# A change to a kernel

A Trainium2 kernel in Tile. Each change is traced through the code before it is run; then its result is given, and at the end why.

## The inputs

The reference program's inputs, by name, type and shape:

~~~text
x: float32 [64, 32, 256]
itok_B_1_198: int32 [64]
itok_B_0_7: int32 [64]
itok_B_0_6: int32 [64]
itok_B_0_15: int32 [64]
L0_cond_weights: float32 [200, 32, 32]
L0_attn_Wq: float32 [2048, 256]
L0_attn_Wk: float32 [2048, 256]
L0_attn_Wv: float32 [2048, 256]
L0_attn_Wg: float32 [2048, 256]
L0_attn_Wo: float32 [256, 2048]
L0_attn_Ws1: float32 [16, 256]
L0_attn_Ws2: float32 [1024, 16]
L0_attn_bs2: float32 [1024]
L0_attn_g_norm_weight: float32 [128]
L0_cond2_Wg: float32 [256, 1024]
L0_cond2_Wu: float32 [256, 1024]
L0_cond2_Wd: float32 [1024, 256]
L0_cond2_Ag: float32 [8, 256, 16]
L0_cond2_Bg: float32 [8, 16, 1024]
L0_cond2_Au: float32 [8, 256, 16]
L0_cond2_Bu: float32 [8, 16, 1024]
L0_cond2_Ad: float32 [8, 1024, 16]
L0_cond2_Bd: float32 [8, 16, 256]
L0_ffn_w1: float32 [682, 256]
L0_ffn_w3: float32 [682, 256]
L0_ffn_w2: float32 [256, 682]
L1_cond_W: float32 [256, 256]
L1_cond_A: float32 [8, 16, 256]
L1_cond_Bm: float32 [8, 256, 16]
L1_cond_scalings: float32 [8]
L1_attn_W_qkv: float32 [256, 768]
L1_attn_b_qkv: float32 [768]
L1_attn_W_dense: float32 [256, 256]
L1_attn_b_dense: float32 [256]
L1_cond2_W: float32 [16, 256, 256]
L1_cond2_b: float32 [16, 256]
L1_ffn_w_gate_up: float32 [1408, 256]
L1_ffn_w_down: float32 [256, 704]
~~~

## The kernel

This version passes the check below. Parts that the changes do not touch are left out, as marked.

~~~python
from contextlib import ExitStack
import numpy as np
import concourse.bass as bass
import concourse.tile as tile
from concourse import mybir
from concourse._compat import with_exitstack
F32 = mybir.dt.float32
I32 = mybir.dt.int32
AF = mybir.ActivationFunctionType
ALU = mybir.AluOpType
AX = mybir.AxisListType
P = 128
B = 64
T = 32
D = 256
NG = 16
ROUND = 12582912.0
_CONST = {}
_NCONST = 0
for _name, _n in (
    ("ident", 128), ("tri", 128), ("pair", 64), ("pair_scaled", 64), ("cos", 32), ("sin", 32), ("cos4", 4),
    ("sin4", 4), ("causal", 32), ("blk4", 4), ("adapter", 1), ("p_mod32", 1), ("p", 1),
# ... lines 23 to 26 left out
_IDX = {"cond_tok": (0, 16), "lora": (16, 80), "lora2": (80, 144), "expert": (144, 208), "expert_tok": (208, 224)}
def _constants():
# ... lines 29 to 31 left out
    def put(name, a):
        lo, hi = _CONST[name]
        c[:, lo:hi] = np.asarray(a, f).reshape(P, hi - lo)
    same = p[:, None] // T == p[None, :] // T
    tri = (same & (p[:, None] <= p[None, :])).astype(f)
    put("ident", np.eye(P))
    put("tri", tri)
    pair = tri[:64, :64]
    put("pair", np.concatenate([pair, pair], 0))
    put("pair_scaled", np.concatenate([pair, pair], 0) * f(128 ** -0.5))
    t = np.arange(T, dtype=f)
    inv = f(1.0) / f(10000.0) ** (np.arange(0, 128, 2, dtype=f) / f(128))
# ... lines 44 to 56 left out
    put("head2", (p[:, None] // 16 % 2 == np.arange(2)[None, :]))
    return c
@with_exitstack
def mk_kernel(
# ... lines 61 to 69 left out
):
    nc = tc.nc
    MULT, ADD, SUB, MAX, MIN = ALU.mult, ALU.add, ALU.subtract, ALU.max, ALU.min
    keep = ctx.enter_context(tc.tile_pool(name="keep", bufs=1))
    psum = ctx.enter_context(tc.tile_pool(name="psum", bufs=8, space=bass.MemoryType.PSUM))
    def bank():
        return psum.tile([P, 512], F32, tag="ps", name="ps")
    ct = keep.tile([P, _NCONST], F32, tag="ct", name="ct")
    nc.sync.dma_start(out=ct, in_=consts)
    it = keep.tile([P, 224], I32, tag="it", name="it")
    nc.sync.dma_start(out=it, in_=idxs)
    def const(name):
        lo, hi = _CONST[name]
        return ct[:, lo:hi]
    ident = const("ident")
    xq = []
    for q in range(8):
        t = keep.tile([P, 2, D], F32, tag=f"x{q}", name=f"x{q}")
# ... lines 88 to 92 left out
    scal = keep.tile([P, 1], F32, tag="scal", name="scal")
    nc.sync.dma_start(out=scal, in_=lscal)
    gnwt = keep.tile([P, 1], F32, tag="gnwt", name="gnwt")
    nc.sync.dma_start(out=gnwt, in_=gnw)
    ones = keep.tile([P, P], F32, tag="ones", name="ones")
    nc.gpsimd.memset(ones, 1.0)
    mhalf = keep.tile([P, 8], F32, tag="mhalf", name="mhalf")
    nc.gpsimd.memset(mhalf, -0.5)
    itf = keep.tile([P, 224], F32, tag="itf", name="itf")
    nc.vector.tensor_copy(itf, it)
    def idx(name, of=itf):
        lo, hi = _IDX[name]
        return of[:, lo:hi]
    cidx = keep.tile([P, NG], I32, tag="cidx", name="cidx")
    nc.vector.tensor_scalar(cidx, idx("cond_tok"), 32.0, const("p_mod32"), MULT, ADD)
    eidx = keep.tile([P, B], I32, tag="eidx", name="eidx")
    nc.vector.tensor_scalar(eidx, idx("expert"), 128.0, const("p"), MULT, ADD)
    m7 = keep.tile([P, B], F32, tag="m7", name="m7")
    nc.vector.tensor_scalar(m7, idx("lora"), const("adapter"), None, ALU.is_equal)
    m6 = keep.tile([P, B], F32, tag="m6", name="m6")
    nc.vector.tensor_scalar(m6, idx("lora2"), const("adapter"), scal, ALU.is_equal, MULT)
    slots = ctx.enter_context(tc.tile_pool(name="slots", bufs=10))
    def slot(name, shape):
        return slots.tile(shape, F32, tag="slot", name=name)
    kept = ctx.enter_context(tc.tile_pool(name="kept", bufs=1))
    f1 = kept.tile([P, 2, 768], F32, tag="f1", name="f1")
    f3 = kept.tile([P, 2, 768], F32, tag="f3", name="f3")
    f2w = kept.tile([P, 6, D], F32, tag="f2w", name="f2w")
    f13 = kept.tile([P, 2, P], F32, tag="f13", name="f13")
    guT = kept.tile([P, 2, 1408], F32, tag="guT", name="guT")
    dnT = kept.tile([P, 6, D], F32, tag="dnT", name="dnT")
    def largest(s, r, v):
        nc.vector.tensor_reduce(s, v, AX.X, MAX, apply_absolute_value=True)
        nc.vector.tensor_scalar(s, s, 1.0 / 127.0, 1e-8, MULT, MAX)
        nc.vector.reciprocal(r, s)
    def rounded(v, s, r):
        nc.vector.tensor_scalar(v, v, r, ROUND, MULT, ADD)
        nc.vector.tensor_scalar(v, v, ROUND, 127.0, SUB, MIN)
        nc.vector.tensor_scalar(v, v, -127.0, s, MAX, MULT)
    def prepare(pool):
        for t, src in ((f1, f1T), (f3, f3T), (f2w, f2T)):
            nc.scalar.dma_start(out=t, in_=src.rearrange("(c p) f -> p c f", p=P))
        nc.gpsimd.memset(dnT[:64, 5, :], 0.0)
        rows = [(wgu[k * P : (k + 1) * P, :], D) for k in range(11)]
        rows += [(wdown[k * P : (k + 1) * P, :], 704) for k in range(2)]
        tiles = {}
        def load_row(k):
            if k < len(rows):
                src, n = rows[k]
                t = pool.tile([P, n], F32, tag=f"row{n}", name=f"row{n}")
                nc.scalar.dma_start(out=t, in_=src)
                tiles[k] = t
        for t in (f1, f3, f2w):
            flat = t.rearrange("p c f -> p (c f)")
            part = pool.tile([P, 1], F32, tag="part", name="part")
            yield
            nc.vector.tensor_reduce(part, flat, AX.X, ADD, apply_absolute_value=True)
            yield
            ps = bank()
            nc.tensor.matmul(ps[:, :1], lhsT=ones, rhs=part, start=True, stop=True)
            s = pool.tile([P, 1], F32, tag="tsc", name="tsc")
            nc.vector.tensor_scalar(s, ps[:, :1], 1.0 / (682 * 256), None, MULT)
            r = pool.tile([P, 1], F32, tag="trc", name="trc")
            nc.vector.reciprocal(r, s)
            for lo in (0, 768):
                v = flat[:, lo : lo + 768]
# ... lines 159 to 163 left out
        for i, t in enumerate((f1, f3)):
            nc.gpsimd.tensor_copy(f13[:, :, i * 64 : (i + 1) * 64], t[:, :, 640:704])
        load_row(0)
        load_row(1)
        for k, (_, n) in enumerate(rows):
            t = tiles.pop(k)
            s = pool.tile([P, 1], F32, tag="qs", name="qs")
            r = pool.tile([P, 1], F32, tag="qr", name="qr")
# ... lines 172 to 175 left out
            if k < 11:
                ps = bank()
                for c in range(2):
                    nc.tensor.transpose(ps[:, c * P : (c + 1) * P], t[:, c * P : (c + 1) * P], ident)
                nc.scalar.copy(
                    guT[:, :, k * P : (k + 1) * P], ps[:, :D].rearrange("p (c f) -> p c f", c=2)
                )
            else:
                cols = slice((k - 11) * P, (k - 10) * P)
                ps, p5 = bank(), bank()
                for c in range(4):
                    nc.tensor.transpose(ps[:, c * P : (c + 1) * P], t[:, c * P : (c + 1) * P], ident)
                nc.tensor.transpose(p5[:, :P], t[:, 512:640], ident)
                nc.tensor.transpose(p5[:, P : 2 * P], t[:, 576:704], ident)
                nc.scalar.copy(dnT[:, 0:4, cols], ps.rearrange("p (c f) -> p c f", c=4))
                nc.scalar.copy(dnT[:, 4, cols], p5[:, :P])
                nc.scalar.copy(dnT[64:, 5, cols], p5[64:, P : 2 * P])
            load_row(k + 2)
    with ExitStack() as s1:
        p1 = s1.enter_context(tc.tile_pool(name="p1", bufs=1))
        work = s1.enter_context(tc.tile_pool(name="work", bufs=2))
        preparing = prepare(s1.enter_context(tc.tile_pool(name="rows", bufs=2)))
        weights = {}
        def load_weights(hq):
            got = []
            for name, src in (("wq", wqT), ("wk", wkT), ("wv", wvT), ("wg", wgT)):
                t = slot(name, [P, 2, 512])
                cols = slice(hq * 512, (hq + 1) * 512)
                if name in ("wv", "wg"):
                    nc.sync.dma_start(out=t, in_=src[:, cols].rearrange("(c p) f -> p c f", p=P))
                else:
                    for c in range(2):
                        halves = src[c * P : (c + 1) * P, cols].rearrange(
                            "p (h half r) -> p half h r", h=4, half=2
                        )
                        for half in range(2):
                            nc.sync.dma_start(
                                out=t[:, c, half * 256 : (half + 1) * 256].rearrange(
                                    "p (h r) -> p h r", h=4
                                ),
                                in_=halves[:, half, :, :],
                            )
                got.append(t)
            t = slot("wo", [P, 4, D])
            nc.sync.dma_start(
                out=t, in_=woT[hq * 512 : (hq + 1) * 512, :].rearrange("(h p) m -> p h m", p=P)
            )
            nc.vector.tensor_scalar(t, t, gnwt, None, MULT)
            weights[hq] = (*got, t)
        ws1c = p1.tile([P, 2, 16], F32, tag="ws1c", name="ws1c")
        nc.sync.dma_start(out=ws1c, in_=ws1T.rearrange("(c p) r -> p c r", p=P))
        ws1 = p1.tile([P, 2, 4, 32], F32, tag="ws1", name="ws1")
        nc.vector.memset(ws1, 0.0)
        for i in range(4):
            nc.vector.tensor_copy(ws1[:, :, i, :16], ws1c)
        ws2 = p1.tile([P, 1024], F32, tag="ws2", name="ws2")
        for i in range(4):
            nc.sync.dma_start(out=ws2[32 * i : 32 * i + 17, :], in_=ws2T)
        load_weights(0)
        load_weights(1)
        cwt = p1.tile([P, NG, T], F32, tag="cwt", name="cwt")
        for g in range(NG):
            nc.gpsimd.indirect_dma_start(
                out=cwt[:, g, :], out_offset=None, in_=condw,
                in_offset=bass.IndirectOffsetOnAxis(ap=cidx[:, g : g + 1], axis=0),
            )
        hsT = []
        for q in range(4):
            t = p1.tile([P, 2, 512], F32, tag=f"hsT{q}", name=f"hsT{q}")
            banks = [bank(), bank()]
            for gi in range(4):
                g = q * 4 + gi
                w4 = work.tile([P, 4, T], F32, tag="w4", name="w4")
                nc.vector.tensor_tensor(
                    w4,
                    cwt[:, g, :].unsqueeze(1).to_broadcast([P, 4, T]),
                    const("blk4").unsqueeze(2).to_broadcast([P, 4, T]),
                    MULT,
                )
                for c in range(2):
                    nc.tensor.matmul(
                        banks[c][:, gi * P : (gi + 1) * P],
                        lhsT=xg[g][:, c * P : (c + 1) * P],
                        rhs=w4.rearrange("p a b -> p (a b)"),
                        start=True, stop=True,
                    )
            for c in range(2):
                nc.scalar.copy(t[:, c, :], banks[c])
            hsT.append(t)
        rT = []
        for q in range(4):
            t = p1.tile([P, 512], F32, tag=f"rT{q}", name=f"rT{q}")
            ps = bank()
            for c in range(2):
# ... lines 270 to 272 left out
                )
            nc.scalar.activation(t, ps, AF.Identity, bias=const("row16"))
            rT.append(t)
        cosb = const("cos").unsqueeze(1).to_broadcast([P, 16, T])
        sinb = const("sin").unsqueeze(1).to_broadcast([P, 16, T])
        steps = [(hq, q) for hq in range(4) for q in range(8)]
        state = [{} for _ in steps]
        def at(i):
            hq, q = steps[i]
            return hq, q, weights[hq], hsT[q // 2], (q % 2) * 256, state[i]
        def project_qk(i, which, pr):
            hq, q, w, hs, lo, s = at(i)
            wt = w[0 if which == "q" else 1]
            ps = bank()
            for half in range(2):
                for c in range(2):
                    nc.tensor.matmul(
                        ps[:, half * 256 : (half + 1) * 256],
                        lhsT=wt[:, c, half * 256 + pr * P : half * 256 + (pr + 1) * P],
                        rhs=hs[:, c, lo : lo + 256], start=(c == 0), stop=(c == 1),
                    )
            a = work.tile([P, 2, 256], F32, tag="ra", name="ra")
            b = work.tile([P, 2, 256], F32, tag="rb", name="rb")
            def by_t(ap):
                return ap.rearrange("p (b t) -> p b t", t=T)
            nc.vector.tensor_tensor(by_t(a.rearrange("p h t -> p (h t)")), by_t(ps), cosb, MULT)
            nc.vector.tensor_tensor(by_t(b.rearrange("p h t -> p (h t)")), by_t(ps), sinb, MULT)
            t = work.tile([P, 2, 256], F32, tag=f"{which}T", name=f"{which}T", bufs=2)
            nc.gpsimd.tensor_tensor(t[:, 0, :], a[:, 0, :], b[:, 1, :], SUB)
            nc.gpsimd.tensor_tensor(t[:, 1, :], a[:, 1, :], b[:, 0, :], ADD)
            s[which, pr] = t
        def project_vg(i, which):
            hq, q, w, hs, lo, s = at(i)
            wt = w[2 if which == "v" else 3]
            for gi in range(2):
                ps = bank()
                for c in range(2):
                    nc.tensor.matmul(
                        ps, lhsT=hs[:, c, lo + gi * P : lo + (gi + 1) * P], rhs=wt[:, c, :],
                        start=(c == 0), stop=(c == 1),
                    )
                t = work.tile([P, 512], F32, tag=which, name=which, bufs=4)
                if which == "v":
                    nc.scalar.copy(t, ps)
                else:
                    nc.scalar.activation(t, ps, AF.Silu)
                s[which, gi] = t
        E32 = float(np.exp(np.float32(32.0)))
        def slots_exp(i):
            hq, q, w, hs, lo, s = at(i)
            r = rT[q // 2]
            es = work.tile([P, 4, 256], F32, tag="es", name="es")
            banks = [bank(), bank()]
            for major in range(2):
                for i in range(2):
                    rows = slice(32 * i, 32 * i + 17)
                    if major == 0:
                        l, m = r[rows, lo + i * P : lo + (i + 1) * P], ws2[rows, hq * 256 : (hq + 1) * 256]
                    else:
                        c0 = hq * 256 + i * P
                        l, m = ws2[rows, c0 : c0 + P], r[rows, lo : lo + 256]
                    nc.tensor.matmul(
                        banks[i][:, major * 256 : (major + 1) * 256], lhsT=l, rhs=m, start=True, stop=True
                    )
            for i in range(2):
                nc.scalar.activation(es[:, i::2, :], banks[i].rearrange("p (k m) -> p k m", k=2), AF.Exp)
            flat = es.rearrange("p k m -> p (k m)")
            nc.vector.tensor_scalar(flat, flat, E32, 1.0 / E32, MIN, MAX)
            s["es"] = es
        def cumsum(i):
            s = state[i]
            ps = bank()
            for gi in range(2):
                nc.tensor.matmul(
                    ps[:, gi * 256 : (gi + 1) * 256], lhsT=const("tri"), rhs=s["es"][:, gi, :],
                    start=True, stop=True,
                )
            t = work.tile([P, 512], F32, tag="enz", name="enz")
            nc.vector.reciprocal(t, ps)
            s["enz"] = t
        def scores(i):
            s = state[i]
            banks = [bank(), bank()]
            for gi in range(2):
                for pr in range(2):
                    k = gi * 2 + pr
                    for half in range(2):
                        for e in range(2):
                            r = slice(64 * e, 64 * e + 64)
                            for bp in range(2):
                                tok = slice(gi * P + bp * 64, gi * P + bp * 64 + 64)
                                nc.tensor.matmul(
                                    banks[e][64 * bp : 64 * bp + 64, k * 64 : (k + 1) * 64],
                                    lhsT=s["k", pr][r, half, tok], rhs=s["q", pr][r, half, tok],
                                    start=(half == 0), stop=(half == 1),
                                )
            aT = work.tile([P, 2, 4, 64], F32, tag="aT", name="aT", bufs=1)
            for e in range(2):
                nc.vector.tensor_tensor(
                    aT[:, e, :, :], banks[e][:, :256].rearrange("p (k t) -> p k t", k=4),
                    const("pair_scaled").unsqueeze(1).to_broadcast([P, 4, 64]), MULT,
                )
            s["aT"] = aT
        def halves(product):
            for h in range(4):
                for bp in range(2):
                    for gi in range(2):
                        at = bp ^ gi
                        product(gi, h, slice(64 * at, 64 * at + 64))
        def attend(i):
            s = state[i]
            banks = [bank(), bank()]
            def product(gi, h, r):
                nc.tensor.matmul(
                    banks[gi][r, h * 64 : (h + 1) * 64], lhsT=s["aT"][r, h % 2, gi * 2 + h // 2, :],
                    rhs=s["es"][r, gi, h * 64 : (h + 1) * 64], start=True, stop=True,
                )
            halves(product)
            ok = work.tile([P, 8, 64], F32, tag="ok", name="ok", bufs=1)
            for gi in range(2):
                nc.vector.tensor_tensor(
                    ok[:, gi * 4 : (gi + 1) * 4, :].rearrange("p h m -> p (h m)"), banks[gi][:, :256],
                    s["enz"][:, gi * 256 : (gi + 1) * 256], MULT,
                )
            nmx = work.tile([P, 8], F32, tag="nmx", name="nmx")
            nc.vector.tensor_reduce(nmx, ok, AX.X, MAX, negate=True)
            qv = work.tile([P, 8, 64], F32, tag="qv", name="qv", bufs=1)
            rs = work.tile([P, 8], F32, tag="rs", name="rs")
            for k in range(8):
                nc.scalar.activation(
                    qv[:, k, :], ok[:, k, :], AF.Exp, bias=nmx[:, k : k + 1],
                    accum_out=rs[:, k : k + 1],
                )
            s["qv"], s["rs"] = qv, rs
        def weigh(i):
            s = state[i]
            qe = work.tile([P, 512], F32, tag="qe", name="qe", bufs=1)
            nc.gpsimd.tensor_tensor(qe, s["qv"].rearrange("p h m -> p (h m)"), s["enz"], MULT)
            e2 = work.tile([P, 8], F32, tag="e2", name="e2")
            nc.vector.scalar_tensor_tensor(e2, s["rs"], 1e-5, s["rs"], MULT, MULT)
            s["qe"], s["e2"] = qe, e2
        def turn_qe(i):
            s = state[i]
            ps = bank()
            for k in range(4):
                nc.tensor.transpose(
                    ps[:, k * P : (k + 1) * P], s["qe"][:, k * P : (k + 1) * P], ident
                )
            t = work.tile([P, 4, P], F32, tag="qeT", name="qeT", bufs=1)
            nc.scalar.copy(t.rearrange("p k t -> p (k t)"), ps)
            s["qeT"] = t
        def mix(i):
            s = state[i]
            banks = [bank(), bank()]
            for k in range(4):
                gi, pr = k // 2, k % 2
                for odd in range(2):
                    r = slice(odd * 64, odd * 64 + 64)
                    for bp in range(2):
                        t = slice(bp * 64, bp * 64 + 64)
                        nc.tensor.matmul(
                            banks[odd][t, k * 64 : (k + 1) * 64],
                            lhsT=s["es"][r, 2 + pr, gi * P + bp * 64 : gi * P + bp * 64 + 64],
                            rhs=s["qeT"][r, k, t], start=True, stop=True,
                        )
            w2T = work.tile([P, 2, 4, 64], F32, tag="w2T", name="w2T", bufs=1)
            for odd in range(2):
                nc.vector.tensor_tensor(
                    w2T[:, odd, :, :], banks[odd][:, :256].rearrange("p (k t) -> p k t", k=4),
                    const("pair").unsqueeze(1).to_broadcast([P, 4, 64]), MULT,
                )
            s["w2T"] = w2T
        def values(i):
            s = state[i]
            f = work.tile([P, 8], F32, tag="f", name="f")
            s["f"] = f
            po = [bank(), bank()]
            def product(gi, h, r):
                nc.tensor.matmul(
                    po[gi][r, h * P : (h + 1) * P], lhsT=s["w2T"][r, h % 2, gi * 2 + h // 2, :],
                    rhs=s["v", gi][r, h * P : (h + 1) * P], start=True, stop=True,
                )
            halves(product)
            for gi in range(2):
                s["po", gi] = po[gi]
            for gi in range(2):
                for h in range(4):
                    sq = work.tile([P, P], F32, tag="sq", name="sq", bufs=1)
                    nc.scalar.activation(
                        sq, s["po", gi][:, h * P : (h + 1) * P], AF.Square,
                        accum_out=f[:, gi * 4 + h : gi * 4 + h + 1],
                    )
        def norm(i):
            s = state[i]
            nc.vector.scalar_tensor_tensor(s["f"], s["f"], 1.0 / P, s["e2"], MULT, ADD)
            f2 = work.tile([P, 8], F32, tag="f2", name="f2")
            nc.gpsimd.tensor_tensor(f2, s["f"], mhalf, ALU.pow)
            for gi in range(2):
                og = work.tile([P, 4, P], F32, tag="og", name="og")
                for h in range(4):
                    k = gi * 4 + h
                    nc.vector.scalar_tensor_tensor(
                        og[:, h, :], s["po", gi][:, h * P : (h + 1) * P], f2[:, k : k + 1],
                        s["g", gi][:, h * P : (h + 1) * P], MULT, MULT,
                    )
                s["og", gi] = og
        def turn_og(i):
            s = state[i]
            for gi in range(2):
                ps = bank()
                for h in range(4):
                    nc.tensor.transpose(ps[:, h * P : (h + 1) * P], s["og", gi][:, h, :], ident)
                t = work.tile([P, 4, P], F32, tag="ogT", name="ogT")
                nc.scalar.copy(t.rearrange("p h t -> p (h t)"), ps)
                s["ogT", gi] = t
        def leave(i):
            hq, q, w, hs, lo, s = at(i)
            ps = bank()
            for gi in range(2):
                for h in range(4):
                    nc.tensor.matmul(
                        ps[:, gi * D : (gi + 1) * D], lhsT=s["ogT", gi][:, h, :], rhs=w[4][:, h, :],
                        start=(h == 0), stop=(h == 3),
                    )
            xf = xq[q].rearrange("p g f -> p (g f)")
            nc.vector.tensor_tensor(xf, ps, xf, ADD)
            s.clear()
        def turn(n):
            def on(i, f, *a):
                if 0 <= i < len(steps):
                    f(i, *a)
            def ahead():
                if 2 <= n < len(steps):
                    next(preparing, None)
            on(n, scores)
            on(n - 1, mix)
            on(n + 1, project_qk, "q", 0)
            on(n + 1, project_qk, "k", 0)
            on(n - 1, values)
            on(n, attend)
            on(n + 1, project_qk, "q", 1)
            on(n + 1, project_qk, "k", 1)
            on(n, weigh)
            ahead()
            on(n + 1, slots_exp)
            on(n, project_vg, "v")
            on(n - 1, norm)
            on(n, project_vg, "g")
            ahead()
            on(n + 1, cumsum)
            on(n - 1, turn_og)
            on(n, turn_qe)
            on(n - 1, leave)
            ahead()
        for n in range(-1, len(steps) + 1):
            turn(n)
            if n in (8, 16):
                load_weights(n // 8 + 1)
        for _ in preparing:
            pass
    w = ctx.enter_context(tc.tile_pool(name="w", bufs=1))
    big = ctx.enter_context(tc.tile_pool(name="big", bufs=1))
    work = ctx.enter_context(tc.tile_pool(name="work2", bufs=2))
    def load(to, src):
        nc.sync.dma_start(out=to, in_=src)
        return to
    def load_w(name, shape, src):
        return load(w.tile(shape, F32, tag=name, name=name), src)
    adapters = slot("adapters", [P, 1024])
    agau = adapters[:, :512].rearrange("p (i c r) -> p i c r", i=2, c=2)
    with nc.allow_non_contiguous_dma(reason="ranks of an adapter"):
        load(agau[:, 0, :, :], ag.rearrange("(c p) r -> p c r", p=P))
        load(agau[:, 1, :, :], au.rearrange("(c p) r -> p c r", p=P))
    cgt, cut = [], []
    def load_gate_up(half):
        for to, name, src in ((cgt, "cgt", cg), (cut, "cut", cu)):
            to.append(load(
                slot(f"{name}{half}", [P, 2, 512]),
                src[:, half * 512 : (half + 1) * 512].rearrange("(c p) f -> p c f", p=P),
            ))
    load_gate_up(0)
# ... lines 554 to 556 left out
    adt = slot("adt", [P, 8, P])
    with nc.allow_non_contiguous_dma(reason="ranks of an adapter"):
        load(adt, ad.rearrange("(c p) r -> p c r", p=P))
    cdt = [
# ... lines 561 to 573 left out
    vb = w.tile([P, 2, 8, 2, 32], F32, tag="vb", name="vb")
    nc.gpsimd.memset(vb.rearrange("p g i e d -> p (g i e d)"), 0.0)
    chunks = [{} for _ in range(8)]
    def two(ap):
        return ap.rearrange("p (g f) -> p g f", g=2)
    def turned(of, name, pool, bufs=None, groups=(0, 1), to=None):
        ps = bank()
        for gi in groups:
            for c in range(2):
                nc.tensor.transpose(
                    ps[:, c * 256 + gi * P : c * 256 + (gi + 1) * P], of(gi, c), ident
                )
        t = pool.tile([P, 2, 256], F32, tag=name, name=name, bufs=bufs) if to is None else to
        cols = slice(groups[0] * P, (groups[-1] + 1) * P)
        nc.scalar.copy(t[:, :, cols], ps.rearrange("p (c t) -> p c t", c=2)[:, :, cols])
        return t
    def of_batch(m, ch):
        return m[:, ch * 8 : ch * 8 + 8].unsqueeze(2).to_broadcast([P, 8, T])
    def by_batch(ap):
        return ap.rearrange("p (b t) -> p b t", t=T)
    def tokens_in(ch):
        c = chunks[ch]
        c["xT"] = turned(lambda gi, k: xq[ch][:, gi, k * P : (k + 1) * P], "xT", big, 2)
    def adapters_in(ch):
        c = chunks[ch]
        ps = bank()
# ... lines 600 to 605 left out
        u = big.tile([P, 2, 256], F32, tag="u", name="u")
# ... lines 607 to 611 left out
        c["hT"] = big.tile([P, 8, 256], F32, tag="hT", name="hT")
    def gate_up(ch, k):
        c = chunks[ch]
        cols = slice(k * P, (k + 1) * P)
        part = slice(k % 4 * P, (k % 4 + 1) * P)
        ps = bank()
        for i, (wt, bt) in enumerate(((cgt[k // 4], bgt), (cut[k // 4], but))):
            o = ps[:, i * 256 : (i + 1) * 256]
            for j in range(2):
                nc.tensor.matmul(o, lhsT=wt[:, j, part], rhs=c["xT"][:, j, :], start=(j == 0), stop=False)
            nc.tensor.matmul(o, lhsT=bt[:, cols], rhs=c["u"][:, i, :], start=False, stop=True)
        sg = work.tile([P, 256], F32, tag="sg", name="sg")
        nc.scalar.activation(sg, ps[:, :256], AF.Silu)
        nc.vector.tensor_tensor(c["hT"][:, k, :], ps[:, 256:], sg, MULT)
    def down_adapters(ch):
        c = chunks[ch]
        ps = bank()
        for k in range(8):
            nc.tensor.matmul(
                ps[:, :256], lhsT=adt[:, k, :], rhs=c["hT"][:, k, :], start=(k == 0), stop=(k == 7)
            )
        ud = big.tile([P, 256], F32, tag="ud", name="ud")
        nc.vector.tensor_tensor(by_batch(ud), by_batch(ps[:, :256]), of_batch(m7, ch), MULT)
        c["ud"] = ud
    def down(ch):
        c = chunks[ch]
        ps = bank()
        for i in range(2):
            o = ps[:, i * 256 : (i + 1) * 256]
            for k in range(8):
# ... lines 642 to 644 left out
                )
            nc.tensor.matmul(o, lhsT=bdt[:, i * P : (i + 1) * P], rhs=c["ud"], start=False, stop=True)
        yT = big.tile([P, 2, 256], F32, tag="yT", name="yT")
        nc.scalar.copy(yT.rearrange("p c t -> p (c t)"), ps)
        c["yT"] = yT
        c["gT"] = big.tile([P, 8, 256], F32, tag="hT", name="gT")
    def ffn_up(ch, k):
        c = chunks[ch]
        yT, gT = c["yT"], c["gT"]
        ps = bank()
        sg = work.tile([P, 256], F32, tag="sg", name="sg")
        if k < 5:
            for i, wt in enumerate((f1, f3)):
                for j in range(2):
# ... lines 659 to 661 left out
                    )
            nc.scalar.activation(sg, ps[:, :256], AF.Silu)
            nc.vector.tensor_tensor(gT[:, k, :], ps[:, 256:], sg, MULT)
        else:
            for j in range(2):
                nc.tensor.matmul(
                    ps[:, :256], lhsT=f13[:, j, :], rhs=yT[:, j, :], start=(j == 0), stop=(j == 1)
                )
            nc.scalar.activation(sg[:64, :], ps[:64, :256], AF.Silu)
            nc.vector.tensor_tensor(gT[:64, 5, :], ps[64:, :256], sg[:64, :], MULT)
    def ffn_down(ch):
        c = chunks[ch]
        ps = bank()
        for gi in range(2):
            for k in range(6):
                n = P if k < 5 else 64
                nc.tensor.matmul(
                    ps[:, gi * D : (gi + 1) * D], lhsT=c["gT"][:n, k, gi * P : (gi + 1) * P],
                    rhs=f2w[:n, k, :], start=(k == 0), stop=(k == 5),
                )
        x = xq[ch].rearrange("p g f -> p (g f)")
        nc.vector.tensor_tensor(x, ps, x, ADD)
    def linear_in(ch):
        c = chunks[ch]
        c["xT"] = turned(lambda gi, k: xq[ch][:, gi, k * P : (k + 1) * P], "xT", big, 2)
        nc.gpsimd.tensor_tensor(xq[ch], xq[ch], db.unsqueeze(1).to_broadcast([P, 2, D]), ADD)
    def linear_adapters(ch):
        c = chunks[ch]
        ps = bank()
        for k in range(2):
            nc.tensor.matmul(
                ps[:, :256], lhsT=la[:, k, :], rhs=c["xT"][:, k, :], start=(k == 0), stop=(k == 1)
            )
        xa = big.tile([P, 256], F32, tag="xa", name="xa")
        nc.vector.tensor_tensor(by_batch(xa), by_batch(ps[:, :256]), of_batch(m6, ch), MULT)
        c["xa"] = xa
    def linear(ch):
        c = chunks[ch]
        ps = bank()
        for i in range(2):
            o = ps[:, i * 256 : (i + 1) * 256]
            for k in range(2):
                nc.tensor.matmul(
                    o, lhsT=lw[:, k, i * P : (i + 1) * P], rhs=c["xT"][:, k, :], start=(k == 0), stop=False
                )
            nc.tensor.matmul(o, lhsT=lbt[:, i * P : (i + 1) * P], rhs=c["xa"], start=False, stop=True)
        eT = big.tile([P, 2, 256], F32, tag="eT", name="eT", bufs=2)
        nc.scalar.copy(eT.rearrange("p c t -> p (c t)"), ps)
        c["eT"] = eT
    def qkv(ch):
        c = chunks[ch]
        qk = work.tile([P, 2, 2, 16, 16], F32, tag="qk", name="qk", bufs=1)
        for gi in range(2):
            for o in range(2):
                ps = bank()
                for k in range(2):
# ... lines 718 to 720 left out
                    )
                def part(ap, lo, n):
                    return ap.rearrange("p (h s d) -> p s h d", s=3, d=16)[:, lo : lo + n, :, :]
                bias = qkvb[:, o * 384 : (o + 1) * 384]
                nc.vector.tensor_tensor(
                    qk[:, gi, :, o * 8 : (o + 1) * 8, :], part(ps[:, :384], 0, 2), part(bias, 0, 2), ADD
                )
                for e in range(2):
                    def of_head(ap):
                        return part(ap, 2, 1)[:, 0, :, :].rearrange("p (i e) d -> p i e d", e=2)[:, :, e, :]
                    nc.vector.tensor_tensor(
                        vb[:, gi, o * 4 : (o + 1) * 4, e, e * 16 : (e + 1) * 16],
                        of_head(ps[:, :384]), of_head(bias), ADD,
                    )
        ra = work.tile([P, 64, 4], F32, tag="ra4", name="ra4", bufs=1)
        rb = work.tile([P, 64, 4], F32, tag="rb4", name="rb4", bufs=1)
        v = qk.rearrange("p g s h d -> p (g s h) d")
        def freq(name, lo, n):
            return const(name)[:, lo : lo + n].unsqueeze(1).to_broadcast([P, 64, n])
        nc.vector.tensor_tensor(ra, v[:, :, 0:4], freq("cos4", 0, 4), MULT)
        nc.vector.tensor_tensor(rb[:, :, 0:2], v[:, :, 2:4], freq("sin4", 0, 2), MULT)
# ... lines 742 to 744 left out
    def turn_qk(ch):
# ... lines 746 to 748 left out
        for which, ps in ((0, pq), (1, pk)):
# ... lines 750 to 755 left out
        qT = work.tile([P, 4, P], F32, tag="qT2", name="qT2", bufs=1)
        nc.scalar.mul(qT.rearrange("p k t -> p (k t)"), pq, 0.25)
        kb = work.tile([P, 16, 2, T], F32, tag="kb", name="kb", bufs=1)
        nc.vector.tensor_tensor(
            kb, by_batch(pk).unsqueeze(2).to_broadcast([P, 16, 2, T]),
            const("head2").unsqueeze(1).unsqueeze(3).to_broadcast([P, 16, 2, T]), MULT,
        )
        c["qT"], c["kb"] = qT, kb
    def attn_scores(ch, k):
# ... lines 765 to 767 left out
        banks = c["banks"]
# ... lines 769 to 779 left out
        s = work.tile([P, 2, 16, T], F32, tag="sc", name="sc", bufs=1)
# ... lines 781 to 787 left out
        mx = work.tile([P, 32], F32, tag="mx2", name="mx2")
# ... lines 789 to 791 left out
    def attn_exp(ch):
        c = chunks[ch]
        flat = c["s"].rearrange("p h j -> p (h j)")
        nc.scalar.activation(flat, flat, AF.Exp)
    def attn_weights(ch):
        c = chunks[ch]
        rs = work.tile([P, 32], F32, tag="rs2", name="rs2")
        nc.vector.tensor_reduce(rs, c["s"], AX.X, ADD)
        nc.vector.reciprocal(rs, rs)
        nc.vector.tensor_tensor(c["s"], c["s"], rs.unsqueeze(2).to_broadcast([P, 32, T]), MULT)
        pT = work.tile([P, 32, T], F32, tag="pT", name="pT", bufs=1)
        nc.vector.transpose(pT.rearrange("p h t -> p (h t)"), c["s"].rearrange("p h j -> p (h j)"))
        c["pT"] = pT
    def attn_values(ch, k):
# ... lines 806 to 808 left out
        banks = c["banks"]
        gi, o = k // 2, k % 2
# ... lines 811 to 821 left out
        aoT = work.tile([P, 4, 4, T], F32, tag="aoT", name="aoT", bufs=1)
# ... lines 823 to 825 left out
    def attn_out(ch):
        c = chunks[ch]
        ps = bank()
        for gi in range(2):
            for o in range(2):
                nc.tensor.matmul(
                    ps[:, gi * D : (gi + 1) * D],
                    lhsT=c["aoT"][:, gi * 2 + o, :, :].rearrange("p b t -> p (b t)"), rhs=dw[:, o, :],
                    start=(o == 0), stop=(o == 1),
                )
        x = xq[ch].rearrange("p g f -> p (g f)")
        nc.vector.tensor_tensor(x, ps, x, ADD)
    experts = {}
    def fetch(ch, b):
        got = experts.setdefault(ch, {})
        if b < 8:
            at, table = eidx[:, ch * 8 + b : ch * 8 + b + 1], ew
            t = work.tile([P, 2, D], F32, tag="we", name="we", bufs=8)
            to = t.rearrange("p c f -> p (c f)")
            got[b] = t
        else:
            at, table = idx("expert_tok", it)[:, ch * 2 + b - 8 : ch * 2 + b - 7], eb
            if b == 8:
                got[8] = work.tile([P, 2, D], F32, tag="eb", name="eb", bufs=1)
            to = got[8][:, b - 8, :]
        row = work.tile([P, 1], I32, tag="at", name="at", bufs=10)
# ... lines 852 to 855 left out
    def experts_in(ch):
        c = chunks[ch]
        c["x3T"] = turned(
            lambda gi, k: xq[ch][:, gi, :].rearrange("p (i two) -> p two i", two=2)[:, k, :], "x3T", work, 1
        )
    def run_experts(ch, groups=(0, 1)):
        c = chunks[ch]
        got = experts[ch]
        bias = got[8]
        ps = bank()
        for gi in groups:
# ... lines 867 to 873 left out
        if groups[0] == 0:
            c["y"] = work.tile([P, 2, D], F32, tag="y", name="y", bufs=1)
            c["y3T"] = work.tile([P, 2, 256], F32, tag="y3T", name="y3T", bufs=1)
# ... lines 877 to 880 left out
        s = work.tile([P, 2], F32, tag="ys", name="ys")
        r = work.tile([P, 2], F32, tag="yr", name="yr")
        largest(s[:, :n], r[:, :n], y[:, g, :] if n > 1 else y[:, groups[0], :])
        for i, gi in enumerate(groups):
            rounded(y[:, gi, :], s[:, i : i + 1], r[:, i : i + 1])
    def turn_y(ch, groups=(0, 1)):
        c = chunks[ch]
        turned(lambda gi, k: c["y"][:, gi, k * P : (k + 1) * P], "", None, None, groups, c["y3T"])
    def quant_up(ch, gi):
        c = chunks[ch]
        h = work.tile([P, 704], F32, tag="h", name="h")
        for n in range(2):
# ... lines 893 to 901 left out
            sg = work.tile([P, 352], F32, tag="sg2", name="sg2")
# ... lines 903 to 905 left out
    def quant_h(ch, gi):
        h = chunks[ch]["h", gi]
        s = work.tile([P, 1], F32, tag="hs", name="hs")
        r = work.tile([P, 1], F32, tag="hr", name="hr")
        largest(s, r, h)
        rounded(h, s, r)
    def turn_h(ch, gi):
        c = chunks[ch]
        if gi == 0:
            c["h3T"] = work.tile([P, 2, 6, P], F32, tag="h3T", name="h3T", bufs=1)
        h, h3T = c["h", gi], c["h3T"]
        ps, last = bank(), bank()
        for k in range(4):
            nc.tensor.transpose(ps[:, k * P : (k + 1) * P], h[:, k * P : (k + 1) * P], ident)
        for k, lo in ((0, 512), (1, 576)):
            nc.tensor.transpose(last[:, k * P : (k + 1) * P], h[:, lo : lo + P], ident)
        nc.scalar.copy(h3T[:, gi, 0:4, :], ps.rearrange("p (k t) -> p k t", k=4))
        nc.scalar.copy(h3T[:, gi, 4:6, :], last[:, :256].rearrange("p (k t) -> p k t", k=2))
    def quant_down(ch, gi):
        c = chunks[ch]
        apart = ch == 7
        if gi == 0:
            c["res"] = work.tile([P, 2, D], F32, tag="res", name="res", bufs=1)
        if gi == 0 or apart:
            c["last"] = bank()
        ps, res = c["last"], c["res"]
# ... lines 932 to 945 left out
        def on(i, f, *a):
            if 0 <= i < 8:
                f(i, *a)
# ... lines 949 to 1056 left out
        for gi in range(2):
# ... lines 1058 to 1064 left out
def kernel(**inputs):
# ... lines 1066 to 1068 left out
    def per_token(i):
        return np.repeat(i.reshape(NG, 4).T, T, axis=0)
    def to_all(i):
        return np.broadcast_to(i[None, :], (P, i.shape[0]))
# ... lines 1073 to 1079 left out
    def ranks(m):
        return m.transpose(1, 0, 2).reshape(m.shape[1], -1)
    def padded(m, axis):
        pad = [(0, 0), (0, 0)]
        pad[axis] = (0, 768 - m.shape[axis])
        return np.pad(m, pad)
# ... lines 1086 to 1125 left out
    for name, v in arrays.items():
        v = np.ascontiguousarray(v)
        sent[f"in_{name}"] = v
        args.append(
            nc.dram_tensor(f"in_{name}", v.shape, mybir.dt.from_np(v.dtype), kind="ExternalInput").ap()
        )
    args.append(nc.dram_tensor("out_0", (B * T, D), F32, kind="ExternalOutput").ap())
# ... lines 1133 to 1137 left out
~~~

## The check

Each version is built for the chip and then run in the instruction-level simulator with its race detector on. The run must end, and the outputs must be finite and agree with the reference within bounds. A version can fail by a data race, a semaphore race, a deadlock, NaN or inf, wrong values, a read of memory that it has not written, or a refusal by the build. The simulator fills memory that was never written with NaN and refuses most reads of bytes that still belong to an earlier tile. Tile gives a tile its slot at its first write; tiles of one tag take their slots in the order in which the code first writes them, while other ready work may be reordered; a deadlock over slots is found when the kernel is built.

## Change 1, to the kernel above

~~~diff
--- before.py
+++ after.py
@@ -220,8 +220,10 @@
             nc.sync.dma_start(
                 out=t, in_=woT[hq * 512 : (hq + 1) * 512, :].rearrange("(h p) m -> p h m", p=P)
             )
+            weights[hq] = (*got, t)
+        def scale_wo(hq):
+            t = weights[hq][4]
             nc.vector.tensor_scalar(t, t, gnwt, None, MULT)
-            weights[hq] = (*got, t)
         ws1c = p1.tile([P, 2, 16], F32, tag="ws1c", name="ws1c")
         nc.sync.dma_start(out=ws1c, in_=ws1T.rearrange("(c p) r -> p c r", p=P))
         ws1 = p1.tile([P, 2, 4, 32], F32, tag="ws1", name="ws1")
@@ -301,6 +303,8 @@
             nc.gpsimd.tensor_tensor(t[:, 0, :], a[:, 0, :], b[:, 1, :], SUB)
             nc.gpsimd.tensor_tensor(t[:, 1, :], a[:, 1, :], b[:, 0, :], ADD)
             s[which, pr] = t
+        def by_parity(ap):
+            return ap.rearrange("p (r e d) -> p r e d", r=2, e=2)
         def project_vg(i, which):
             hq, q, w, hs, lo, s = at(i)
             wt = w[2 if which == "v" else 3]
@@ -315,7 +319,11 @@
                 if which == "v":
                     nc.scalar.copy(t, ps)
                 else:
-                    nc.scalar.activation(t, ps, AF.Silu)
+                    to, of = by_parity(t), by_parity(ps)
+                    nc.scalar.activation(to[:, :, 0, :], of[:, :, 0, :], AF.Silu)
+                    for half in range(2):
+                        here, there = slice(half * 64, half * 64 + 64), slice(64 - half * 64, P - half * 64)
+                        nc.scalar.activation(to[here, :, 1, :], of[there, :, 1, :], AF.Silu)
                 s[which, gi] = t
         E32 = float(np.exp(np.float32(32.0)))
         def slots_exp(i):
@@ -339,16 +347,24 @@
             flat = es.rearrange("p k m -> p (k m)")
             nc.vector.tensor_scalar(flat, flat, E32, 1.0 / E32, MIN, MAX)
             s["es"] = es
+        def quarters(product):
+            for flip in range(2):
+                for e in range(2):
+                    for at in range(2):
+                        out = at ^ e
+                        product(at ^ flip, e, slice(64 * at, 64 * at + 64), slice(64 * out, 64 * out + 64))
         def cumsum(i):
             s = state[i]
-            ps = bank()
+            banks = [bank(), bank()]
+            def product(gi, e, rows, out):
+                nc.tensor.matmul(
+                    by_parity(banks[gi][:, :256])[out, :, e, :], lhsT=const("pair")[rows, :],
+                    rhs=by_parity(s["es"][:, gi, :])[rows, :, e, :], start=True, stop=True,
+                )
+            quarters(product)
+            t = work.tile([P, 512], F32, tag="enz", name="enz")
             for gi in range(2):
-                nc.tensor.matmul(
-                    ps[:, gi * 256 : (gi + 1) * 256], lhsT=const("tri"), rhs=s["es"][:, gi, :],
-                    start=True, stop=True,
-                )
-            t = work.tile([P, 512], F32, tag="enz", name="enz")
-            nc.vector.reciprocal(t, ps)
+                nc.vector.reciprocal(t[:, gi * 256 : (gi + 1) * 256], banks[gi][:, :256])
             s["enz"] = t
         def scores(i):
             s = state[i]
@@ -373,21 +389,17 @@
                     const("pair_scaled").unsqueeze(1).to_broadcast([P, 4, 64]), MULT,
                 )
             s["aT"] = aT
-        def halves(product):
-            for h in range(4):
-                for bp in range(2):
-                    for gi in range(2):
-                        at = bp ^ gi
-                        product(gi, h, slice(64 * at, 64 * at + 64))
         def attend(i):
             s = state[i]
             banks = [bank(), bank()]
-            def product(gi, h, r):
-                nc.tensor.matmul(
-                    banks[gi][r, h * 64 : (h + 1) * 64], lhsT=s["aT"][r, h % 2, gi * 2 + h // 2, :],
-                    rhs=s["es"][r, gi, h * 64 : (h + 1) * 64], start=True, stop=True,
-                )
-            halves(product)
+            for pr in range(2):
+                def product(gi, e, rows, out):
+                    h = pr * 2 + e
+                    nc.tensor.matmul(
+                        banks[gi][out, h * 64 : (h + 1) * 64], lhsT=s["aT"][rows, e, gi * 2 + pr, :],
+                        rhs=s["es"][rows, gi, h * 64 : (h + 1) * 64], start=True, stop=True,
+                    )
+                quarters(product)
             ok = work.tile([P, 8, 64], F32, tag="ok", name="ok", bufs=1)
             for gi in range(2):
                 nc.vector.tensor_tensor(
@@ -433,7 +445,8 @@
                         nc.tensor.matmul(
                             banks[odd][t, k * 64 : (k + 1) * 64],
                             lhsT=s["es"][r, 2 + pr, gi * P + bp * 64 : gi * P + bp * 64 + 64],
-                            rhs=s["qeT"][r, k, t], start=True, stop=True,
+                            rhs=s["qeT"][r, k, (bp ^ odd) * 64 : (bp ^ odd) * 64 + 64],
+                            start=True, stop=True,
                         )
             w2T = work.tile([P, 2, 4, 64], F32, tag="w2T", name="w2T", bufs=1)
             for odd in range(2):
@@ -447,12 +460,14 @@
             f = work.tile([P, 8], F32, tag="f", name="f")
             s["f"] = f
             po = [bank(), bank()]
-            def product(gi, h, r):
-                nc.tensor.matmul(
-                    po[gi][r, h * P : (h + 1) * P], lhsT=s["w2T"][r, h % 2, gi * 2 + h // 2, :],
-                    rhs=s["v", gi][r, h * P : (h + 1) * P], start=True, stop=True,
-                )
-            halves(product)
+            for pr in range(2):
+                def product(gi, e, rows, out):
+                    h = pr * 2 + e
+                    nc.tensor.matmul(
+                        po[gi][out, h * P : (h + 1) * P], lhsT=s["w2T"][rows, e, gi * 2 + pr, :],
+                        rhs=s["v", gi][rows, h * P : (h + 1) * P], start=True, stop=True,
+                    )
+                quarters(product)
             for gi in range(2):
                 s["po", gi] = po[gi]
             for gi in range(2):
@@ -483,7 +498,12 @@
                 for h in range(4):
                     nc.tensor.transpose(ps[:, h * P : (h + 1) * P], s["og", gi][:, h, :], ident)
                 t = work.tile([P, 4, P], F32, tag="ogT", name="ogT")
-                nc.scalar.copy(t.rearrange("p h t -> p (h t)"), ps)
+                to = t.rearrange("p (r e) t -> p r e t", e=2)
+                of = ps.rearrange("p (r e t) -> p r e t", r=2, e=2)
+                nc.scalar.copy(to[:, :, 0, :], of[:, :, 0, :])
+                for half in range(2):
+                    here, there = slice(half * 64, half * 64 + 64), slice(64 - half * 64, P - half * 64)
+                    nc.scalar.copy(to[:, :, 1, here], of[:, :, 1, there])
                 s["ogT", gi] = t
         def leave(i):
             hq, q, w, hs, lo, s = at(i)
@@ -506,28 +526,31 @@
                     next(preparing, None)
             on(n, scores)
             on(n - 1, mix)
+            on(n + 1, slots_exp)
             on(n + 1, project_qk, "q", 0)
             on(n + 1, project_qk, "k", 0)
             on(n - 1, values)
             on(n, attend)
+            on(n + 1, cumsum)
             on(n + 1, project_qk, "q", 1)
             on(n + 1, project_qk, "k", 1)
             on(n, weigh)
             ahead()
-            on(n + 1, slots_exp)
             on(n, project_vg, "v")
             on(n - 1, norm)
             on(n, project_vg, "g")
             ahead()
-            on(n + 1, cumsum)
             on(n - 1, turn_og)
             on(n, turn_qe)
             on(n - 1, leave)
             ahead()
-        for n in range(-1, len(steps) + 1):
-            turn(n)
-            if n in (8, 16):
-                load_weights(n // 8 + 1)
+        with tc.manual_schedule():
+            for n in range(-1, len(steps) + 1):
+                turn(n)
+                if n in (8, 16):
+                    load_weights(n // 8 + 1)
+                if n % 8 == 0 and n < 32:
+                    scale_wo(n // 8)
         for _ in preparing:
             pass
     w = ctx.enter_context(tc.tile_pool(name="w", bufs=1))
~~~

### Trace

1. The hunks, in order.
- `load_weights`: the scaling of `wo` by `gnwt` moves into `scale_wo(hq)`; tag `slot`, 10 slots.
- `by_parity`: a new view `p (r e d)`, r=2, e=2.
- `project_vg`: the Silu of `g` becomes three activations, and the odd heads swap partition halves.
- `quarters` is new; `cumsum` uses two banks, `pair`, strided PSUM outputs and two reciprocals into `enz`.
- `halves` goes; `attend` writes odd heads at `out = at ^ e`.
- `mix`: the column half of `qeT` becomes `bp ^ odd`.
- `values`: same swap into `po`.
- `turn_og`: three copies into `ogT`, odd heads swapped along the free axis.
- `turn`: `slots_exp(n+1)` and `cumsum(n+1)` move earlier; tags `es`, `enz`, `ps`.
- Main loop: wrapped in `tc.manual_schedule()`; `scale_wo` at n = 0, 8, 16, 24.

2. `quarters` by hand, as (gi, e, rows, out). flip 0: (0,0,0:64,0:64), (1,0,64:128,64:128), (0,1,0:64,64:128), (1,1,64:128,0:64). flip 1: (1,0,0:64,0:64), (0,0,64:128,64:128), (1,1,0:64,64:128), (0,1,64:128,0:64). All eight (gi, e, at) occur once, so each bank is written on both halves for both parities.

3. Does `cumsum` keep its values? `by_parity` of 256 columns has d=64, head h = 2r+e. The output `[out, :, e, :]` is [64, 2, 64], the rhs likewise, lhsT `pair[rows]` is [64, 64]. `tri` is block-diagonal in blocks of 32, so both 64-blocks equal `tri[:64, :64]`, which `pair` holds on either half. Columns 0:256 of both banks are fully written before the reciprocals. Every matmul has `start=True, stop=True`; the Trainium skill, PSUM — Partial Sum Buffer, states that the first flag clears bits, not data, so earlier results in the bank survive. `enz` now holds odd heads with token halves swapped.

4. Does the swap stay consistent? `attend` writes odd heads swapped, so `ok = banks * enz` pairs like with like; `nmx`, `qv`, `rs`, `qe`, `e2` index by head k = 4gi+h and inherit it. In `turn_qe`, block k holds heads 2pr (rows 0:64) and 2pr+1 (rows 64:128); for the odd rows, column j holds token j^64. `mix` with odd=1, bp=0 reads columns 64:128, which hold tokens 0:64: the right ones. So `w2T` is unswapped. `values` writes `po` swapped for e=1, matching `f`, `e2`, `f2`. For `g`, d=128: half 0 gives here 0:64, there 64:128; half 1 gives here 64:128, there 0:64; all of `t` is written, swapped for odd heads. `turn_og` copies `of[:, :, 1, there]` to `here`, restoring token order for `leave`. The layouts agree throughout.

5. Are the shifted activations legal? ScalarE reads PSUM partitions 64:128 and writes SBUF partitions 0:64, 64 partitions each, starting on quadrant boundaries, partitions taken from dim 0, fp32. A shift between input and output start is not something the Trainium skill speaks to for ScalarE; this stays a small build risk.

6. Row tiles in one bank. The PSUM page warns that two row tiles must not write one bank × quadrant at once. In `attend`, pr=0, bank 0: product 1 (rows 0:64, out 0:64), product 3 (rows 0:64, out 64:128), product 6 (rows 64:128, out 64:128), product 8 (rows 64:128, out 0:64). Products 3 and 6 differ in row tile and share quadrants. Between them lie product 4 (rows 64:128) and product 5 (rows 0:64), so product 6 has a matmul of each row group ahead of it. At the pr boundary, product 8 (rows 64:128, out 0:64, bank 0) is followed directly by pr=1 product 1 (rows 0:64, out 0:64, bank 0): different row tiles, same bank, same quadrants, adjacent. `values` repeats this on `po[0]`. The old `halves` ran gi 0 rows 0, gi 1 rows 64, gi 0 rows 64, gi 1 rows 0, then gi 0 rows 0, each with out equal to rows, so different row tiles always wrote different quadrants of a bank. The new order does not have that property. Matmuls have queue order only, so nothing printed separates these two writes: a possible bank conflict, met at `attend(0)` in turn 0.

7. `es` slots, pool `work`, bufs 2. Reads of es(i): `cumsum`, `attend(i)`, `mix(i)` in turn i+1. In turn n, `slots_exp(n+1)` takes the slot of es(n-1), whose last reader `mix(n-1)` is the line before. Turn 1: es(2) replaces es(0) after `mix(0)`. Turn 30: es(31) replaces es(29) after `mix(29)`. Closed by the order of those two lines.

8. `enz`, bufs 2. enz(n+1) takes the slot of enz(n-1), last read by `weigh(n-1)` in the previous turn. No cycle.

9. PSUM, 8 slots. The long-lived banks are `po(n-1)`, read until `norm(n-1)`. Allocations after `values`: `attend` 2, `cumsum` 2, `project_qk` 2, `ahead` up to 2, `v` 2: po plus six, then further requests. If a slot comes from any freed bank, the two held by `po` leave six that are drained by instructions written before `norm`. Before the change the sequence was attend 2, qk 2, ahead, slots_exp 2, v 2, the same count of 8 plus `ahead`, so the demand before `norm` is unchanged. Each of those banks has its reader written right after it, ahead of `norm`.

10. Weights under program order. `slot` has 10 slots; hq 0 and 1 fill them. `load_weights(2)` after turn 8 needs the slots of hq 0: `wq`/`wk` last read in turn 6, `wv`/`wg` in turn 7, `wo` by `leave(7)` in turn 8. All precede it. `load_weights(3)` after turn 16 follows `leave(15)` likewise. First read of hq 2 is `project_qk(16)` in turn 15, of hq 3 in turn 23.

11. `scale_wo`. n = -1 gives remainder 7, skipped. After turn 0 it scales hq 0; first reader `leave(0)` is in turn 1. After turn 8, hq 1, read by `leave(8)` in turn 9. After turns 16 and 24, hq 2 and 3, loaded after turns 8 and 16. Each is scaled once, before its first read; n = 32 is excluded.

12. `manual_schedule` now wraps the main loop. In written order every slot release traced above precedes its reuse. The yields of `prepare` are partly left out. SBUF tiles keep their shapes.

13. Weighing. Values, coverage, slots and scaling all close. The one open access is the pair at the pr boundary of step 6: a change of row tile into bank 0, quadrants 0 and 1, in adjacent matmuls, in both `attend` and `values`, where the old code never mixed row tiles in a quadrant. No semaphore line closes it. The two write disjoint columns, which the skill says does not excuse a collision. It stands in the instruction stream on every schedule that keeps written order, and ranks above the build risk of step 5. The forecast is a PSUM bank conflict reported as a race, with a pass the next most likely result.

Verdict before the run: it fails with a data race (chance of passing: 45 in 100).

### Result

The version failed with a data race.

~~~text
PsumBankConflict: PSUM bank conflict (core 0): PE WRITE(ps_355) and the earlier PE WRITE(ps_355) both use PSUM bank 7, partitions 0-31, and nothing orders them: the earlier instruction is PE instruction #56 and engine PE is only synchronized with PE instructions through #44. PSUM collision: two Tensor Engine matmuls from different row tiles (stationary operands at SBUF partitions 64 and 0, tiling mode 64x64) write the same PSUM bank quadrant (partitions 0-63 and 0-63) without ordering. The PE array runs different row tiles of one tiling mode concurrently; on trn2 this is NRT error 1004 (PSUM_COLLISION) at 4 or more fp32 columns per matmul and silently wrong sums at 1-2 columns.
Prior Instruction I-359 :  PE Matmult out=[dt.float32@ps_355_set+64:[[512, 64], [128, 2], [1, 64]]] in=[dt.float32@es_320_set+65856:[[1024, 64], [128, 2], [1, 64]], dt.float32@ct_61_set+32128:[[498, 64], [1, 64]]] start_tensor_calc=True stop_tensor_calc=True tile_size=(64, 64) tile_position=(64, 0) 
Current Instruction I-360 :  PE Matmult out=[dt.float32@ps_355_set:[[512, 64], [128, 2], [1, 64]]] in=[dt.float32@es_320_set+256:[[1024, 64], [128, 2], [1, 64]], dt.float32@ct_61_set+256:[[498, 64], [1, 64]]] start_tensor_calc=True stop_tensor_calc=True tile_size=(64, 64) tile_position=(0, 0) 
~~~

## Trying a fix

I-359 has tile position (64, 0). Its `es` offset is 65856 = 64 * 1024 + 256 + 64, hence gi=1, e=1, rows 64:128, out 0:64. I-360 has position (0, 0) and offset 256: gi=1, e=0, rows 0:64, out 0:64. They are products 4 and 5 of `quarters` in `cumsum`, adjacent where `flip` turns, both in `banks[1]`. Step 6 had this kind of clash but named only the `pr` boundary of `attend` and `values`. The cause is `out = at ^ e` with banks chosen by `gi`: each 64-partition half of a bank receives both row tiles. Reordering would only move the pairs apart. Choosing the bank by `e` gives each half one row tile, `at = out ^ e`, and columns by `gi` and pair still fit. `attend` and `values` need the same, with all their readers.

~~~diff
--- before.py
+++ after.py
@@ -359,11 +359,15 @@
             def product(gi, e, rows, out):
                 nc.tensor.matmul(
-                    by_parity(banks[gi][:, :256])[out, :, e, :], lhsT=const("pair")[rows, :],
+                    banks[e][out, gi * P : (gi + 1) * P].rearrange("p (r d) -> p r d", r=2),
+                    lhsT=const("pair")[rows, :],
                     rhs=by_parity(s["es"][:, gi, :])[rows, :, e, :], start=True, stop=True,
                 )
             quarters(product)
             t = work.tile([P, 512], F32, tag="enz", name="enz")
-            for gi in range(2):
-                nc.vector.reciprocal(t[:, gi * 256 : (gi + 1) * 256], banks[gi][:, :256])
+            for e in range(2):
+                nc.vector.reciprocal(
+                    t.rearrange("p (k e d) -> p k e d", k=4, e=2)[:, :, e, :],
+                    banks[e][:, :256].rearrange("p (k d) -> p k d", k=4),
+                )
             s["enz"] = t
         def scores(i):
@@ -397,13 +401,14 @@
                     h = pr * 2 + e
                     nc.tensor.matmul(
-                        banks[gi][out, h * 64 : (h + 1) * 64], lhsT=s["aT"][rows, e, gi * 2 + pr, :],
+                        banks[e][out, (gi * 2 + pr) * 64 : (gi * 2 + pr + 1) * 64],
+                        lhsT=s["aT"][rows, e, gi * 2 + pr, :],
                         rhs=s["es"][rows, gi, h * 64 : (h + 1) * 64], start=True, stop=True,
                     )
                 quarters(product)
             ok = work.tile([P, 8, 64], F32, tag="ok", name="ok", bufs=1)
-            for gi in range(2):
+            for e in range(2):
                 nc.vector.tensor_tensor(
-                    ok[:, gi * 4 : (gi + 1) * 4, :].rearrange("p h m -> p (h m)"), banks[gi][:, :256],
-                    s["enz"][:, gi * 256 : (gi + 1) * 256], MULT,
+                    ok[:, e::2, :], banks[e][:, :256].rearrange("p (k m) -> p k m", k=4),
+                    s["enz"].rearrange("p (k e m) -> p k e m", k=4, e=2)[:, :, e, :], MULT,
                 )
             nmx = work.tile([P, 8], F32, tag="nmx", name="nmx")
@@ -465,5 +470,6 @@
                     h = pr * 2 + e
                     nc.tensor.matmul(
-                        po[gi][out, h * P : (h + 1) * P], lhsT=s["w2T"][rows, e, gi * 2 + pr, :],
+                        po[e][out, (gi * 2 + pr) * P : (gi * 2 + pr + 1) * P],
+                        lhsT=s["w2T"][rows, e, gi * 2 + pr, :],
                         rhs=s["v", gi][rows, h * P : (h + 1) * P], start=True, stop=True,
                     )
@@ -475,5 +481,5 @@
                     sq = work.tile([P, P], F32, tag="sq", name="sq", bufs=1)
                     nc.scalar.activation(
-                        sq, s["po", gi][:, h * P : (h + 1) * P], AF.Square,
+                        sq, s["po", h % 2][:, (gi * 2 + h // 2) * P : (gi * 2 + h // 2 + 1) * P], AF.Square,
                         accum_out=f[:, gi * 4 + h : gi * 4 + h + 1],
                     )
@@ -488,5 +494,6 @@
                     k = gi * 4 + h
                     nc.vector.scalar_tensor_tensor(
-                        og[:, h, :], s["po", gi][:, h * P : (h + 1) * P], f2[:, k : k + 1],
+                        og[:, h, :], s["po", h % 2][:, (gi * 2 + h // 2) * P : (gi * 2 + h // 2 + 1) * P],
+                        f2[:, k : k + 1],
                         s["g", gi][:, h * P : (h + 1) * P], MULT, MULT,
                     )
~~~

Every 64-partition half of the `cumsum`, `attend` and `values` banks now receives one row tile, so no order of products can bring the reported collision about. Bank counts and first-write order stay the same. `cumsum` and `attend` fill 256 columns per bank, `values` all 512, and the readers map head 4gi + 2pr + e back. The risks are an index slip in the strided views and a later fault that the stop in the first `cumsum` hid, such as one under `manual_schedule`. Chance of passing: 83 in 100.

The patched version passed the check.

The pass confirms that banks chosen by `e` remove the collision and that the regrouped readers keep the values; the patched version was not run on a chip. This cures the fault: each bank half now has one row tile. No hunk was run alone. Given up: `norm` reads both `po` banks for either `gi`, so `po[0]` stays held into the `gi` = 1 work. "named only" is too narrow: step 6 also weighed "Products 3 and 6".

## Why change 1 failed

The rule comes from the Trainium skill, PSUM — Partial Sum Buffer: matmuls from different row tiles of one tiling mode must not write one bank × quadrant at once, and software must order them. Before the change, `cumsum` used all 128 rows of `tri`, and `halves` kept output partitions equal to input rows.

A chip would be harmed: each matmul of the reported pair writes 128 fp32 columns, and that page reports error 1004 from 4 columns.

The trace in hindsight. The right rule was applied to a later pair than the one reported. Step 6 decided the verdict, but followed only bank 0 in `attend` and `values`, and set aside products 3 and 6 without a rule. Step 2 had already listed the adjacent products 4 and 5; step 3 checked `cumsum` for values alone. Step 13 is false in "The one open access": the flip boundary collides in all three callers. Step 9 rested on left-out yields for `ahead`. The build accepted the shifted activations (step 5) and `manual_schedule` (step 12), and the patched version passed with both in place.

To carry over. When a change alters the row tile, the output partitions or the bank of matmuls that use only part of the array's rows, list bank, output partitions and row tile for every product in every caller of the helper, and check each bank for a quadrant written from two row tiles with nothing but queue order between the writes.
